# A change to a kernel

A Trainium2 kernel in raw Bass. Each change is traced through the code before it is run; then its result is given, and at the end why.

## The inputs

From the reference program:

~~~python
kernel_name = 'mk_gnn_ffn_d2_gnn_r32_ca5d2a'
~~~

The reference program's inputs, by name, type and shape:

~~~text
x: float32 [3125, 256]
src: int32 [50000]
dst: int32 [50000]
edge_weight: float32 [50000]
L0_gnn_weight: float32 [256, 256]
L0_ffn_router_w: float32 [8, 256]
L0_ffn_w1: float32 [8, 682, 256]
L0_ffn_w2: float32 [8, 256, 682]
L0_ffn_w3: float32 [8, 682, 256]
L1_gnn_W: float32 [256, 256]
L1_gnn_b: float32 [256]
L1_ffn_gamma: float32 [256]
L1_ffn_beta: float32 [256]
L1_ffn_Wr: float32 [256, 8]
L1_ffn_br: float32 [8]
L1_ffn_W1: float32 [8, 256, 512]
L1_ffn_b1: float32 [8, 512]
L1_ffn_W2: float32 [8, 512, 256]
L1_ffn_b2: float32 [8, 256]
~~~

## The kernel

This version passes the check below. Parts that the changes do not touch are left out, as marked.

~~~python
import concourse.bass as bass
from concourse import mybir
from contextlib import ExitStack
FP32 = mybir.dt.float32
FP16 = mybir.dt.float16
BF16 = mybir.dt.bfloat16
I32 = mybir.dt.int32
ALU = mybir.AluOpType
ACT = mybir.ActivationFunctionType
AX = mybir.AxisListType
P = 128
NODES, C = 3125, 256
EDGES = 50000
NT = 26
FULL = NODES // P
REST = NODES - FULL * P
ROWS = NT * P
NB = FULL + 1
EC = 392
ELAST = EDGES - (P - 1) * EC
PADKEY = NT * P
NCH = 416
# ... lines 23 to 29 stand in the diff
DU = 14
E8 = 8
H0 = 682
H0C = 6
H0R = H0 - 5 * P
H1 = 512
TT = 56
# ... lines 37 to 42 stand in the diff
BIG = 3.0e38
HALF = H0 // 2
CLAMPED = "table() limits the offsets to those of the last tile or expert before they are stored"
class Chain:
    def __init__(self, eng, sem):
        self.eng, self.sem, self.n, self.i, self.per, self.start = eng, sem, 0, None, 0, 0
    def __call__(self, ins, wait=True):
# ... lines 50 to 53 left out
    def at(self):
# ... lines 55 to 57 left out
    def sync(self):
        self.eng.wait_ge(self.sem, self.at())
    def loop(self, count, per, body, lo=0):
        if lo == 0:
            body(0)
            lo = 1
        entry = self.n
        with self.eng.Fori(lo, count) as i:
            self.n, self.i, self.per, self.start = 0, i, per, entry - lo * per
            body(i)
            assert self.n == per, (self.n, per)
            self.i, self.n = None, entry + (count - lo) * per
# ... lines 70 to 73 left out
def turns(eng, count, body, peel=1):
    for i in range(peel):
        body(i)
    with eng.Fori(peel, count) as i:
        body(i)
def gnn_moe_program(nc, x_in, src, dst, edge_weight, w_gnn0, router0, w1_0, w2_0, w3_0,
                    w_gnn1, b_gnn1, gamma, beta, wr1, br1, w1_1, b1_1, w2_1, b2_1, out):
    ctx = ExitStack()
    with ctx:
        def sb(name, shape, dt=FP32):
            return ctx.enter_context(nc.sbuf_tensor(name, shape, dt))
        def sem(name):
            return ctx.enter_context(nc.semaphore(name))
# ... lines 87 to 96 left out
        X = sb("X", [P, NT * C])
        A = sb("A", [P, NT * C])
        W = sb("W", [P, 34112])
        S = sb("S", [P, 6 * C])
        iota_f = sb("iota_f", [P, P])
        ident = sb("ident", [P, P])
        below = sb("below", [P, P])
        ones = sb("ones", [P, P])
        iota_h = sb("iota_h", [P, NCH], FP16)
# ... lines 106 to 110 left out
        goff = [goff_sb[0:1, :], goff_sb[32:33, :]]
# ... lines 112 to 116 left out
        small = sb("small", [P, 192])
# ... lines 118 to 121 left out
        ps = ctx.enter_context(nc.psum_tensor("ps", [P, 8, 512], FP32))
# ... lines 123 to 125 left out
        exp_out = S[:, 0:2 * C].rearrange("p (s c) -> p s c", s=2)
        def earr(k):
            return X[:, k * EC:(k + 1) * EC]
        key_f, low_f, oth_f, wh_f, wm_f, wl_f, lane_f, chunk_f, pos_f, t1_f, t2_f = [earr(k) for k in range(11)]
        key_i, oth_i, t1_i, t2_i = [earr(k).bitcast(I32) for k in range(11, 15)]
        w_f = earr(15)
# ... lines 132 to 145 stand in the diff
        LB = LO + SU * 2 * 64
        Lb = A[:, LB:LB + SU * 4 * 64].bitcast(BF16).rearrange("p (s k n) -> p s k n", s=SU, k=4)
        low_oh = S[:, 0:DU * 64].bitcast(BF16).rearrange("p (s n) -> p s n", s=DU)
        tile_oh = S[:, DU * 64:DU * 64 + DU * NT // 2].bitcast(BF16).rearrange("p (s n) -> p s n", s=DU)
        ZW = NCH // 4
        zero = A[:, NT * C - ZW:NT * C]
        raw13 = A[:, 0:2 * 1536].rearrange("p (w j c) -> p w j c", w=2, j=H0C)
        raw2 = A[:, 3072:3072 + 2 * H0].rearrange("p (m h) -> p m h", m=2)
        W13N = 2 * 2 * H0
        W2N = H0C * C
        W13 = W[:, 0:E8 * W13N]
        W2 = W[:, E8 * W13N:E8 * (W13N + W2N)]
        wg0 = S[:, TP * C:TP * C + 2 * C].rearrange("p (k n) -> p k n", k=2)
        rwn = W[0:E8, E8 * (W13N + W2N) - C:E8 * (W13N + W2N)]
        rwT = sb("rwT", [P, 2, E8])
# ... lines 161 to 219 left out
        incl = small[:, 32:58]
        padn = small[:, 64:90]
# ... lines 222 to 226 left out
        const_ready = sem("const_ready")
        dve_step = sem("dve_step")
        act_step = sem("act_step")
        pool_step = sem("pool_step")
        x_half_loaded = [sem(f"x_half{h}_loaded") for h in range(2)]
        x_loaded = sem("x_loaded")
        wg0_loaded = sem("wg0_loaded")
# ... lines 234 to 243 left out
        token_ready = sem("token_ready")
        kept_loaded = sem("kept_loaded")
# ... lines 246 to 252 stand in the diff
        ffn1_loaded = sem("ffn1_loaded")
        small_mm_in = sem("small_mm_in")
        small_mm_out = sem("small_mm_out")
# ... lines 256 to 267 left out
        proj = [{n: sem(f"proj{k}_{n}") for n in ("xn", "tr", "xt", "mm", "ev")} for k in range(4)]
# ... lines 269 to 274 left out
        xs_loaded = [[sem(f"xs{m}_loaded{s}") for s in range(2)] for m in range(2)]
        ys_stored = [[sem(f"ys{m}_stored{s}") for s in range(2)] for m in range(2)]
        y_gathered = [[sem(f"y{m}_gathered{s}") for s in range(TP)] for m in range(2)]
        comb_used = [sem(f"comb{m}_used") for m in range(2)]
        out_done = sem("out_done")
        block = ctx.enter_context(nc.Block())
        NI = NT // 2
# ... lines 282 to 290 left out
        def in_registers(engine, row, lo, n, most):
            part = row[0:1, lo:lo + n] if isinstance(lo, int) else row[0:1, bass.ds(lo, n)]
# ... lines 293 to 295 left out
        def load_edges(eng, arr, vec, done):
            eng.dma_start(arr[0:P - 1, :], vec[0:(P - 1) * EC].rearrange("(p t) -> p t", t=EC)).then_inc(done, 16)
            eng.dma_start(arr[P - 1:P, 0:ELAST], vec[(P - 1) * EC:EDGES].rearrange("(p t) -> p t", p=1)).then_inc(done, 16)
        @block.sync
        def _(sp):
            sp.dma_start(x3[:, 0:NI, :], x_in[0:NI * P, :].rearrange("(t p) c -> p t c", p=P)).then_inc(x_half_loaded[0], 16)
            sp.dma_start(x3[:, NI:FULL, :], x_in[NI * P:FULL * P, :].rearrange("(t p) c -> p t c", p=P)).then_inc(x_half_loaded[1], 16)
            sp.wait_ge(const_ready, 1)
            sp.dma_start(x3[0:REST, FULL, :], x_in[FULL * P:NODES, :]).then_inc(x_half_loaded[1], 16)
            sp.dma_start(wg0, w_gnn0.rearrange("(k p) n -> p k n", p=P)).then_inc(wg0_loaded, 16)
            sp.dma_start(rwn, router0).then_inc(wg0_loaded, 16)
# ... lines 307 to 313 left out
                def turn(i, halves=2):
                    for h in range(halves):
                        q = TP * i + 2 * h
                        sp.wait_ge(ready, q + 2)
                        sp.nop(nofuse=True)
                        sp.dma_start(rows[:, q:q + 2, :] if isinstance(q, int) else rows[:, bass.ds(q, 2), :],
                                     from_slots[:, 2 * h:2 * h + 2, :]).then_inc(done[h], 16)
                turns(sp, FT, turn)
                turn(FT, TR // 2)
            store_tiles(support_t, ot, proj[0]["ev"], support_out)
            for h in range(2):
                sp.wait_ge(placed[0][h], 64 * (CP // 8))
            sp.wait_ge(sort_mm, EC - CP)
# ... lines 327 to 333 left out
            sp.wait_ge(hops_added[0], NCH)
# ... lines 335 to 339 left out
            def mixture(m):
                yr = y_t[m].rearrange("(t p) c -> t p c", p=P)
                def store(q, s):
                    sp.wait_ge(ffn[m]["ys"], q + 1)
                    sp.nop(nofuse=True)
                    row = yr[q, :, :] if isinstance(q, int) else yr[bass.ds(q, 1), :, :].rearrange("t p c -> (t p) c")
                    sp.dma_start(row, ys[:, s, :]).then_inc(ys_stored[m][s], 16)
# ... lines 347 to 389 left out
        def _(pool):
# ... lines 391 to 400 left out
            def at(ap, lo, n):
                return ap[:, lo:lo + n] if isinstance(lo, int) else ap[:, bass.ds(lo, n)]
            def hop(h):
                edges = idx_s[0 if h == 0 else 1]
                rows = hop_rows[h]
                def turn(i):
                    for half in range(2):
                        g0 = i * GU + 8 * half
                        after(pool, hops_mm[h], g0 - 8)
                        st = istage[:, 8 * half:8 * half + 8]
                        stage((st, at(edges, g0, 8)))
                        for g in range(8):
                            pool.indirect_dma_start(rows[:, 8 * half + g, :], None, tables[h],
                                                    bass.IndirectOffsetOnAxis(ap=st[:, g:g + 1], axis=0)
                                                    ).then_inc(row_gathered[8 * half + g], 16)
                pch.loop(HT, 2, turn)
            def place(k, places, words, count, n):
                def turn(i):
                    for half in range(2):
                        place_group(k, places, words, i * 2 * n + n * half, half, n, i * (16 * n))
                pch.loop(count, 4, turn)
            def place_group(k, places, words, c0, half, n, done_before):
# ... lines 423 to 427 left out
                for g in range(n):
                    pool.indirect_dma_start(sorted_t[k], bass.IndirectOffsetOnAxis(ap=st[:, g:g + 1], axis=0),
                                            pst[:, g, :], None).then_inc(placed[k][half], 16)
# ... lines 431 to 434 left out
                def turn(i):
                    st = istage[:, 16:18]
                    for s in range(2):
                        after(pool, xs_loaded[m][s], i * 16)
                    stage((st, at(token_of, 2 * i, 2)))
                    for s in range(2):
                        if not (isinstance(i, int) and i == 0):
                            pool.wait_ge(ffn[m]["tx"], 2 * i + (s - 1))
                            pool.nop(nofuse=True)
                        pool.indirect_dma_start(xs[:, s, :], None, xn_t,
                                                bass.IndirectOffsetOnAxis(ap=st[:, s:s + 1], axis=0)
                                                ).then_inc(xs_loaded[m][s], 16)
                        if m == 0:
                            place_group(1, place1A, words1A, i * 2 * GP + (PRE * 2 * (GP + 1) + GP * s), s, GP,
                                        i * (16 * GP) + 16 * PRE * (GP + 1))
# ... lines 450 to 453 left out
                def turn(i, halves=2):
                    for h in range(halves):
                        t = TP * i + 2 * h
                        after(pool, comb_used[m], t - 2)
                        st = istage[:, 20 + 4 * h:24 + 4 * h].rearrange("p (k s) -> p k s", k=2)
                        stage((st, gath_i[:, :, t:t + 2] if isinstance(t, int) else gath_i[:, :, bass.ds(t, 2)]))
                        for s in range(2):
                            for k in range(2):
                                pool.indirect_dma_start(yg[:, 2 * h + s, k, :], None, y_t[m],
                                                        bass.IndirectOffsetOnAxis(ap=st[:, k, s:s + 1], axis=0)
                                                        ).then_inc(y_gathered[m][2 * h + s], 16)
# ... lines 465 to 490 left out
        def _(pe):
            def project(k, rhs, n):
                sm = proj[k]
                def product(q, s):
                    pe.wait_ge(sm["xt"], q + 1)
                    after(pe, sm["ev"], q - (TP - 1))
                    for b in range(2):
                        last = nc.tensor.matmul(ps[:, TP + s, 0:n], xT[k][:, s, b * P:(b + 1) * P], rhs[:, b, :],
                                                start=(b == 0), stop=(b == 1))
                    last.then_inc(sm["mm"], 1)
                def turn(i, tiles=TP):
                    for s in range(tiles):
                        q = TP * i + s
                        pe.wait_ge(sm["xn"], q + 1)
                        after(pe, sm["xt"], q - (TP - 1))
                        for b in range(2):
                            last = nc.tensor.transpose(ps[:, s, b * P:(b + 1) * P], xn[k][:, s, b * P:(b + 1) * P], ident[:, :])
                        last.then_inc(sm["tr"], 1)
                    if not (isinstance(i, int) and i == 0):
                        for s in range(TP):
                            product(TP * (i - 1) + s, s)
                turns(pe, FT, turn, peel=2)
# ... lines 513 to 529 stand in the diff
                    for t in range(NB):
                        last = nc.tensor.matmul(ps[:, 6, 0:TT], inv_lane[:, t, :], inv_tile[:, t, :],
# ... lines 532 to 539 stand in the diff
                            n = P if j < 5 else H0R
                            last = nc.tensor.transpose(ps[:, 2 * b + j // 4, (j % 4) * P:(j % 4) * P + n],
# ... lines 542 to 547 stand in the diff
                    for mb in range(2):
                        last = nc.tensor.transpose(ps[0:n, 4 + j // 2, j % 2 * C + mb * P:j % 2 * C + (mb + 1) * P],
# ... lines 550 to 559 stand in the diff
                    q = SU * i + s
                    pe.wait_ge(sort_onehot, q + 1)
                    pe.wait_ge(sort_weighted, q + 1)
                    start = isinstance(i, int) and s == 0
                    for j in range(5):
                        piece = Lh[:, s, j, :] if j < 2 else Lb[:, s, j - 1, :]
                        last = nc.tensor.matmul(ps[:, j, 0:NCH], piece, oc[:, s, :],
                                                start=start, stop=not start, skip_group_check=True)
                    last.then_inc(sort_mm, 1)
            def hop(h):
                rows, oh = hop_rows[h], hop_oh[h]
                def turn(i):
                    for g in range(GU):
                        q = GU * i + g
                        pe.wait_ge(row_gathered[g], i * 16 + (16 * HT * h + 16))
                        pe.wait_ge(hops_oh[h], q + 1)
                        after(pe, hops_added[h], q - 3)
                        nc.tensor.matmul(ps[:, g % 4, 0:C], oh[:, g % 4, :], rows[:, g, :],
# ... lines 578 to 585 stand in the diff
            def mixture(m):
                sm = ffn[m]
                nj = H0C if m == 0 else 4
                def rows_of(j):
                    return H0R if (m == 0 and j == 5) else P
                def turn_x(q, s, i):
                    pe.wait_ge(xs_loaded[m][s], i * 16 + 16)
                    for b in range(2):
                        last = nc.tensor.transpose(ps[:, 6, b * P:(b + 1) * P], xs[:, s, b * P:(b + 1) * P], ident[:, :])
                    last.then_inc(sm["tx"], 1)
                def turn_h(q):
                    pe.wait_ge(sm["hh"], q + 1)
                    for j in range(nj):
                        n = rows_of(j)
                        last = nc.tensor.transpose(ps[0:n, 4 + j // 4, (j % 4) * P:(j % 4 + 1) * P], hh[:, j * P:j * P + n], ident[:, :])
                    last.then_inc(sm["th"], 1)
                def up(q, e):
                    pe.wait_ge(sm["fT"], q + 1)
                    if m == 0:
                        for part in range(4):
                            for b in range(2):
                                at = b * 2 * H0 + part * HALF
                                last = nc.tensor.matmul(ps[:, part, 0:HALF], fT[:, b * P:(b + 1) * P],
                                                        W13[:, bass.ds(e * W13N + at, HALF)], start=(b == 0), stop=(b == 1))
                        last.then_inc(sm["h"], 1)
                    else:
                        for b in range(2):
                            last = nc.tensor.matmul(ps[:, 0, :], fT[:, b * P:(b + 1) * P],
                                                    W1b[:, bass.ds(e * (2 * H1) + b * H1, H1)], start=(b == 0), stop=(b == 1))
                        last.then_inc(sm["h"], 1)
                def down(q, e, count=None):
# ... lines 617 to 619 left out
                    if count is not None:
                        pe.wait_ge(counted_onehot, count + 1)
# ... lines 622 to 624 left out
                    for j in range(nj):
                        n = rows_of(j)
                        last = nc.tensor.matmul(ps[:, 7, 0:C], hT[0:n, j * P:(j + 1) * P],
                                                w[0:n, bass.ds(e * n_w + j * C, C)], start=(j == 0), stop=(j == nj - 1))
                    last.then_inc(sm["y"], 1)
                def expert(q):
                    return in_registers(ON_PE, eoff, q, 1, E8 - 1)[0]
                def turn(i):
                    for s in range(2):
                        q = 2 * i + s
                        turn_x(q, s, i)
                        if not (isinstance(i, int) and s == 0):
                            turn_h(q - 1)
                        up(q, expert(q))
                        if not (isinstance(i, int) and s == 0):
                            down(q - 1, expert(q - 1), i if m == 0 and s == 1 else None)
                turns(pe, TT // 2, turn)
                turn_h(TT - 1)
                down(TT - 1, expert(TT - 1))
            pe.wait_ge(raw_copied, 12 * E8)
            turns(pe, (EC - CP) // SU, sort_columns)
# ... lines 646 to 652 stand in the diff
            pe.wait_ge(gnn1_loaded, 16 * 8)
            for b in range(2):
                for mb in range(2):
                    last = nc.tensor.transpose(ps[:, b, mb * P:(mb + 1) * P], wgn[:, mb, b * P:(b + 1) * P], ident[:, :])
            last.then_inc(small_mm_out, 1)
            hop(1)
            hop(2)
# ... lines 660 to 666 stand in the diff
            mixture(1)
        @block.scalar
        def _(act):
            AF = nc.scalar.activation
            def project(k, evacuate):
                sm = proj[k]
                def evacuation(q, s, n):
                    act.wait_ge(sm["mm"], q + 1)
                    after(act, support_out[s // 2], n * 16)
                    AF(ot[:, s, :], ps[:, TP + s, 0:C], ACT.Copy).then_inc(sm["ev"], 1)
                def turn(i, tiles=TP):
                    for s in range(tiles):
                        q = TP * i + s
                        act.wait_ge(sm["tr"], q + 1)
                        after(act, sm["mm"], q - (TP - 1))
                        if k == 3:
                            scale_shift(xT[k][:, s, :], ps[:, s, 0:C]).then_inc(sm["xt"], 1)
                        else:
                            AF(xT[k][:, s, :], ps[:, s, 0:C], ACT.Copy).then_inc(sm["xt"], 1)
                    if evacuate and not (isinstance(i, int) and i == 0):
                        for s in range(TP):
                            evacuation(TP * (i - 1) + s, s, i - 1)
                turns(act, FT, turn, peel=2)
                turn(FT, TR)
                if evacuate:
                    for s in range(TR):
                        evacuation(TP * FT + s, s, FT)
            def scale_shift(out_ap, in_ap):
                for b in range(2):
                    last = AF(out_ap[:, b * P:(b + 1) * P], in_ap[:, b * P:(b + 1) * P], ACT.Identity,
                              scale=gamT[:, b:b + 1], bias=betT[:, b:b + 1])
                return last
# ... lines 699 to 718 stand in the diff
                        for half in range(2):
                            n += 1
# ... lines 721 to 735 stand in the diff
                    act.wait_ge(sort_onehot_plain, q + 1)
                    after(act, sort_mm, q - SU + 1)
                    for j, part in enumerate((wh_f, wm_f, wl_f)):
                        last = AF(Lb[:, s, 1 + j, :], Lb[:, s, 0, :], ACT.Copy, scale=col(part, q + CP))
                    last.then_inc(sort_weighted, 1)
            turns(act, (EC - CP) // SU, weigh)
            def mixture(m):
                sm = ffn[m]
                def transposed_x(q):
# ... lines 745 to 747 left out
                    else:
                        AF(fT, ps[:, 6, 0:C], ACT.Copy).then_inc(sm["fT"], 1)
                def transposed_h(q):
                    act.wait_ge(sm["th"], q + 1)
                    if m == 0:
                        AF(hT[:, 0:512], ps[:, 4, :], ACT.Copy)
                        AF(hT[:, 512:640], ps[:, 5, 0:P], ACT.Copy)
                        AF(hT[0:H0R, 640:768], ps[0:H0R, 5, P:2 * P], ACT.Copy).then_inc(sm["hT"], 1)
                    else:
                        AF(hT[:, 0:512], ps[:, 4, :], ACT.Copy).then_inc(sm["hT"], 1)
                def nonlinear(q):
                    if m == 0:
                        act.wait_ge(sm["h"], q + 1)
                        for part in range(2):
                            AF(sil[:, part * HALF:(part + 1) * HALF], ps[:, part, 0:HALF], ACT.Silu).then_inc(sm["act"], 1)
# ... lines 763 to 765 left out
                def turn(i):
                    for s in range(2):
                        q = 2 * i + s
                        transposed_x(q)
                        if not (isinstance(i, int) and s == 0):
                            transposed_h(q - 1)
                        nonlinear(q)
                turns(act, TT // 2, turn)
                transposed_h(TT - 1)
            root(2)
            project(1, False)
# ... lines 777 to 783 stand in the diff
            AF(dinv[:, :], dinv2[:, :], ACT.Sqrt)
            root(4)
            project(2, False)
            act.wait_ge(dve_to_act, 5)
            def exps(i):
                for s in range(2):
                    t = 2 * i + s
                    after(act, act_step, t)
                    AF(exp_out[:, s, :], tile(a3, t), ACT.Exp, bias=col(rstd, t), accum_out=col(dinv2, t)).then_inc(act_step, 1)
            turns(act, NI, exps)
            act.wait_ge(act_step, 1 + NT)
# ... lines 795 to 800 left out
        @block.vector
        def _(dve):
# ... lines 803 to 808 stand in the diff
                ch.sync()
                for t in range(NI):
                    ch(V.bn_aggr(mv[:, NI * half + t, :], stats[:, t, :]), wait=False)
                ch.sync()
            def inverse_root(k):
# ... lines 814 to 821 stand in the diff
                inverse_root(k)
            def normalise(t, out_ap, scale):
                return V.tensor_scalar(out_ap, tile(x3, t), mv_mean(t), col(scale, t), ALU.subtract, ALU.mult)
            def mv_mean(t):
                return mv[:, bass.ds(t, 1), 0:1].rearrange("p a b -> p (a b)") if not isinstance(t, int) else mv[:, t, 0:1]
            ch(V.memset(small[:, :], 0.0), wait=False)
            ch(V.memset(x3[:, FULL:NT, :], 0.0))
            V.memset(zero, 0.0).then_inc(const_ready, 1)
            V.memset(ones[:, :], 1.0).then_inc(const_ready, 1)
            dve.wait_ge(pool_step, 3)
            V.tensor_scalar(ident[:, :], iota_f[:, :], pcol[:, :], None, ALU.is_equal).then_inc(const_ready, 1)
            V.tensor_scalar(below[:, :], iota_f[:, :], pcol[:, :], None, ALU.is_gt).then_inc(const_ready, 1)
            layernorm_stats(1, x_half_loaded)
            def give(i, tiles=TP):
                for s in range(tiles):
                    q = TP * i + s
                    after(dve, proj[0]["tr"], q - (TP - 1))
                    normalise(q, xn[0][:, s, :], rstd).then_inc(proj[0]["xn"], 1)
            turns(dve, FT, give)
            give(FT, TR)
            def padded_ends(n, bits):
                ch(V.tensor_scalar(i1[:, 0:n], ps[:, 7, 32:32 + n], float((1 << bits) - 1), None, ALU.add))
                ch(V.tensor_scalar(i2[:, 0:n], i1[:, 0:n], bits, bits, ALU.arith_shift_right, ALU.logical_shift_left))
                ch(V.tensor_copy(padn[:, 0:n], i2[:, 0:n]))
# ... lines 846 to 855 stand in the diff
                ch(V.tensor_scalar(low_i, key, P - 1, None, ALU.bitwise_and))
                ch(V.tensor_copy(tile_out, tile_i), wait=False)
                ch(V.tensor_scalar(low_out, low_i, 1.0, None, ALU.add))
            def running(b, key, bucket, first, oh_t, scan_t, pos):
                ch(V.tensor_scalar(oh_t, key, bucket, None, ALU.is_equal))
# ... lines 861 to 871 stand in the diff
            V.memset(oth_i, 0).then_inc(edges_cleared, 1)
            dve.wait_ge(edges_loaded[0], 96)
            split_key(key_i, low_f, key_f, t2_i, t1_i)
            ch(V.tensor_scalar(oth_f, oth_i, -float(MID), None, ALU.add), wait=False)
            for b in range(NB):
# ... lines 877 to 879 left out
            V.memset(pos_f, 0.0).then_inc(small_mm_in, 1)
            bf = t1_i.bitcast(BF16)[:, 0:EC]
            for n, part in enumerate((wh_f, wm_f, wl_f)):
                ch(V.tensor_copy(bf, w_f if n == 0 else t1_f))
                ch(V.tensor_copy(part, bf))
                if n < 2:
                    ch(V.tensor_tensor(t1_f, w_f if n == 0 else t1_f, part, ALU.subtract))
            for n, part in enumerate((low_f, oth_f, w_f)):
# ... lines 888 to 898 stand in the diff
            dve.wait_ge(raw_transposed, 11 * E8)
            def sort_columns(i):
                for s in range(SU):
                    q = SU * i + s
                    c = q + CP
                    after(dve, sort_mm, q - SU + 1)
                    V.tensor_scalar(Lb[:, s, 0, :], iota_h[:, 0:P], col(lane_f, c), None, ALU.is_equal).then_inc(sort_onehot_plain, 1)
                    V.tensor_scalar(oc[:, s, :], iota_h[:, :], col(chunk_f, c), None, ALU.is_equal)
# ... lines 907 to 913 stand in the diff
            ch(V.scalar_tensor_tensor(idx_s[0][:, :], back0[:, :, 1], float(MID), ps[:, 1, 0:NCH], ALU.add, ALU.add), wait=False)
            ch(V.tensor_tensor(wgt_s[:, :], back0[:, :, 2], ps[:, 4, 0:NCH], ALU.add))
            ch(V.tensor_tensor(wgt_s[:, :], wgt_s[:, :], ps[:, 3, 0:NCH], ALU.add))
            V.tensor_tensor(wgt_s[:, :], wgt_s[:, :], ps[:, 2, 0:NCH], ALU.add).then_inc(sort_ready[0], 1)
# ... lines 918 to 921 left out
            def hop(h):
# ... lines 923 to 938 left out
                def turn(i, beside=()):
                    for g in range(GU):
                        q = GU * i + g
                        if g % 8 == 0:
                            offs = offsets_of(q)
                        onehot(q, g)
                        if not (isinstance(i, int) and i == 0 and g < 2):
                            add(q - 2, (g - 2) % GU, offs[g % 8])
                        if g in beside:
                            beside[g](i)
# ... lines 949 to 961 left out
                dve.wait_ge(hops_added[h], NCH)
# ... lines 963 to 969 left out
            def second_count(n):
                def count(i):
                    b = 5 * i - 5 + n
                    ch(V.tensor_scalar(tb1, key1, iota_f[:, bass.ds(b, 1)], None, ALU.is_equal, ALU.add,
                                       accum_out=cnt[:, bass.ds(b, 1)]))
                return count
# ... lines 976 to 985 stand in the diff
            def second_places(i):
                a_i, b_i = ta1.bitcast(I32), tb1.bitcast(I32)
# ... lines 988 to 990 left out
                ch(V.scalar_tensor_tensor(pos1, b_i, float(NCH), a_i, ALU.mult, ALU.add))
                ch(V.tensor_scalar(ta1, iota_h[:, 0:EC], float(SLOTS - (P - 1) * NCH + 1), None, ALU.add))
# ... lines 993 to 999 stand in the diff
            dve.wait_ge(x_loaded, 32)
            V.scalar_tensor_tensor(X[:, :], A[:, :], 0.0, X[:, :], ALU.max, ALU.add).then_inc(relu_added, 1)
            dve.wait_ge(relu_added, 1)
            def route_project(k):
                m = 0 if k == 1 else 1
                def turn(i, tiles=TP):
                    for s in range(tiles):
                        q = TP * i + s
                        after(dve, proj[k]["tr"], q - (TP - 1))
                        if s % 2 == 0:
                            after(dve, xn_stored[m][s // 2], i * 16)
                        normalise(q, xn[k][:, s, :], rstd).then_inc(proj[k]["xn"], 1)
                    if not (isinstance(i, int) and i == 0):
                        take(TP * (i - 1), TP)
                def take(q, n):
                    dve.wait_ge(proj[k]["mm"], q + n)
                    dstt = lg[:, bass.ds(q, n), :] if not isinstance(q, int) else lg[:, q:q + n, :]
                    got = ps[:, TP:TP + n, 0:E8]
                    if k == 1:
                        V.tensor_copy(dstt, got).then_inc(proj[k]["ev"], n)
                    else:
                        V.tensor_tensor(dstt, got, br_s.rearrange("p (a e) -> p a e", a=1).to_broadcast([P, n, E8]),
                                        ALU.add).then_inc(proj[k]["ev"], n)
# ... lines 1023 to 1025 left out
                dve.wait_ge(proj[k]["ev"], NT)
            def bc(v):
                return v.rearrange("p (t a) -> p t a", a=1).to_broadcast([P, NT, E8])
            def masks(val, drop):
# ... lines 1030 to 1042 left out
                for k in range(2):
                    mk = MS[:, :, k * NT + FULL]
                    ch(V.tensor_scalar(v3[:, 0:1], pcol[:, :], float(REST), None, ALU.is_lt))
                    ch(V.tensor_scalar(mk, mk, v3[:, 0:1], None, ALU.mult))
# ... lines 1047 to 1053 stand in the diff
                    ch(V.tensor_tensor_scan(ft1, MS[:, e, :], MS[:, e, :], init[:, e:e + 1], ALU.add, ALU.max))
                    ch(V.tensor_tensor(ft1, ft1, MS[:, e, :], ALU.mult))
# ... lines 1056 to 1066 left out
                for k in range(2):
# ... lines 1068 to 1075 left out
                    V.tensor_tensor(inv_tile, inv_tile, spread(v1b[:, 0:NB], TT), ALU.mult).then_inc(token_onehots, 1)
# ... lines 1077 to 1081 left out
                V.tensor_scalar(token_of[:, :], ps[:, 6, 0:TT], float(MID), None, ALU.add).then_inc(token_ready, 1)
            def combine(m):
                def turn(i, tiles=TP):
                    for s in range(tiles):
                        t = TP * i + s
# ... lines 1087 to 1093 stand in the diff
            route_project(1)
            ch(V.tensor_reduce(v1, lg, AX.X, ALU.max))
            V.tensor_tensor(tb, lg, bc(v1), ALU.subtract).then_inc(dve_to_act, 1)
            dve.wait_ge(act_to_dve, 3)
            ch(V.tensor_reduce(v1, ta, AX.X, ALU.add))
# ... lines 1099 to 1107 left out
            def mixture(m):
                sm = ffn[m]
                def some(arr, lo, n):
                    part = arr[:, lo:lo + DU] if isinstance(lo, int) else arr[:, bass.ds(lo, DU)]
                    return part.rearrange("p (t a) -> p t a", a=1).to_broadcast([P, DU, n])
                def hidden(q):
                    if m == 0:
                        for part in range(2):
                            dve.wait_ge(sm["act"], q * 2 + (part + 1))
# ... lines 1117 to 1119 left out
                    else:
                        e = in_registers(ON_DVE, eoff, q, 1, E8 - 1)[0]
                        dve.wait_ge(sm["h"], q + 1)
                        V.tensor_tensor(sil[:, 0:H1], ps[:, 0, :], b1b[:, bass.ds(e * H1, H1)], ALU.add).then_inc(sm["bias"], 1)
                def result(q, s, i):
# ... lines 1125 to 1132 left out
                    else:
                        V.tensor_tensor(ys[:, s, :], ps[:, 7, 0:C], b2b[:, bass.ds(e * C, C)], ALU.add).then_inc(sm["ys"], 1)
                def turn(i):
                    if m == 0:
                        after(dve, sm["y"], 2 * i - 1)
                        V.tensor_tensor(low_oh, iota_h[:, 1:P + 1].rearrange("p (a n) -> p a n", a=1).to_broadcast([P, DU, P]),
                                        some(words1A[:, :, 0], i * DU, P), ALU.is_equal)
                        V.tensor_tensor(tile_oh, iota_h[:, 0:NT].rearrange("p (a n) -> p a n", a=1).to_broadcast([P, DU, NT]),
                                        some(key1A, i * DU, NT), ALU.is_equal).then_inc(counted_onehot, 1)
                    for s in range(2):
                        q = 2 * i + s
                        hidden(q)
                        if s == 1:
                            result(q - 1, 0, i)
                        elif not (isinstance(i, int) and i == 0):
                            result(q - 1, 1, i - 1)
# ... lines 1149 to 1153 left out
            dve.wait_ge(placed_back[1], 16)
            ch(V.tensor_scalar(low_s[1][:, :], back1[:, :, 0], -1.0, None, ALU.add), wait=False)
# ... lines 1156 to 1162 stand in the diff
                    t = 2 * i + s
                    ch(normalise(t, tile(a3, t), cnt), wait=False)
            loop(NI, 2, scaled)
            V.memset(v_signal, 0.0).then_inc(hop_start[1], 1)
            hop(1)
            def rescale(i):
                for s in range(2):
                    t = 2 * i + s
                    ch(V.tensor_scalar(tile(a3, t), tile(a3, t), col(dinv2, t), None, ALU.mult), wait=False)
# ... lines 1172 to 1174 left out
            def logits(i, tiles=TP):
                for s in range(tiles):
                    t = TP * i + s
                    after(dve, proj[2]["tr"], t - (TP - 1))
                    V.tensor_scalar(xn[2][:, s, :], tile(a3, t), col(dinv, t), None, ALU.mult).then_inc(proj[2]["xn"], 1)
# ... lines 1180 to 1182 left out
            def take_logits(t, s):
                dve.wait_ge(proj[2]["mm"], t + 1)
                ch(V.tensor_tensor(tile(a3, t), ps[:, TP + s, 0:C], bg, ALU.add))
                V.tensor_reduce(col(rstd, t), tile(a3, t), AX.X, ALU.max, negate=True).then_inc(proj[2]["ev"], 1)
# ... lines 1187 to 1191 left out
            dve.wait_ge(proj[2]["ev"], NT)
# ... lines 1193 to 1234 left out
~~~

## The check

Each version is built for the chip and then run in the instruction-level simulator with its race detector on. The run must end, and the outputs must be finite and agree with the reference within bounds. A version can fail by a data race, a semaphore race, a deadlock, NaN or inf, wrong values, a read of memory that it has not written, or a refusal by the build. The simulator fills memory that was never written with NaN and refuses most reads of bytes that still belong to an earlier tile. The race detector takes semaphore waits and drains, with what follows from them, as order. Queue order serves between TensorE's matmuls and transposes, except in the row-tile case below; on another engine it does not order a compute instruction's write after an earlier compute instruction's read, whatever the distance. It also counts as data races, when nothing orders them, two engines on one PSUM bank and 32-partition quadrant, reads included; two matmuls from different row tiles of one tiling mode into one bank and quadrant; and two Pool instructions in which different Q7 cores both read or both write the same 16 partitions, the cores being counted from each operand's start partition. A wait on an engine's compute instruction covers its earlier compute instructions. Most reads of SBUF or PSUM bytes last written under another tensor's name are refused, padding included.

## Change 1, to the kernel above

~~~diff
--- before.py
+++ after.py
@@ -23,7 +23,7 @@
 RANK_AT = 6
 GU = 16
 HT = NCH // GU
-CP = 184
+CP = 168
 SLOTS = P * NCH
 MID = 1600
 SU = 4
@@ -37,6 +37,7 @@
 TP = 4
 FT = NT // TP
 TR = NT - FT * TP
+FIRST = 3
 PRE = 4
 GP = (EC // (TT // 2) - 2) // 2
 EPS = 1e-5
@@ -132,14 +133,14 @@
         assert 16 * EC <= NT * C
         words0 = X[:, 11 * EC:11 * EC + 3 * CP].rearrange("p (t w) -> p t w", w=3)
         back0 = X[:, 0:3 * NCH].rearrange("p (t w) -> p t w", w=3)
-        gs0, gc0 = X[0:1, 8 * EC:8 * EC + NCH], X[0:1, 8 * EC + NCH:8 * EC + 2 * NCH]
+        behind0 = X[0:NB, 6 * EC:6 * EC + NCH]
         K0 = GU * C + 4 * P
         kept = X[:, K0:K0 + 4 * EC]
         words1 = kept[:, 0:2 * EC].rearrange("p (t w) -> p t w", w=2)
         place1 = kept[:, 2 * EC:3 * EC].bitcast(I32)
         key1 = kept[:, 3 * EC:4 * EC]
         ta1, tb1, pos1 = [S[:, k * EC:(k + 1) * EC] for k in range(3)]
-        gs1, gc1 = S[32:33, 0:NCH], S[32:33, NCH:2 * NCH]
+        behind1 = S[0:NB, 0:NCH]
         oc = A[:, 0:SU * NCH // 2].bitcast(BF16).rearrange("p (s n) -> p s n", s=SU)
         LO = SU * NCH // 2
         Lh = A[:, LO:LO + SU * 2 * 64].bitcast(FP16).rearrange("p (s k n) -> p s k n", s=SU, k=2)
@@ -246,7 +247,7 @@
         counted_onehot = sem("counted_onehot")
         edges_cleared = sem("edges_cleared")
         x_free = sem("x_free")
-        raw_loaded = sem("raw_loaded")
+        raw_loaded = [sem(f"raw_w{k}_loaded") for k in (1, 3, 2)]
         raw_transposed = sem("raw_transposed")
         raw_copied = sem("raw_copied")
         gnn1_loaded = sem("gnn1_loaded")
@@ -513,17 +514,13 @@
                 turn(FT, TR)
                 for s in range(TR):
                     product(TP * FT + s, s)
-            pe.wait_ge(const_ready, 4)
-            pe.wait_ge(wg0_loaded, 32)
-            project(0, wg0, C)
-            pe.wait_ge(proj[0]["ev"], NT)
-            for b in range(2):
-                last = nc.tensor.transpose(ps[:, 4, b * E8:(b + 1) * E8], rwn[:, b * P:(b + 1) * P], ident[0:E8, 0:E8])
-            last.then_inc(small_mm_out, 1)
             def prefix(k, n):
                 pe.wait_ge(small_mm_in, k)
                 nc.tensor.matmul(ps[:, 7, 0:n], below[:, :], cnt[:, 0:n], start=True, stop=True)
                 nc.tensor.matmul(ps[:, 7, 32:32 + n], ones[:, :], cnt[:, 0:n], start=True, stop=True).then_inc(small_mm_out, 1)
+            def buckets_behind(k, below_t):
+                pe.wait_ge(small_mm_in, k)
+                nc.tensor.matmul(ps[0:33, 6, 0:NCH], ones[0:NB, 0:33], below_t, start=True, stop=True).then_inc(small_mm_out, 1)
             def invert(m):
                 for k in range(2):
                     pe.wait_ge(token_onehots, 2 * m + k + 1)
@@ -532,8 +529,8 @@
                                                 start=(k == 0 and t == 0), stop=(k == 1 and t == NB - 1), skip_group_check=True)
                     last.then_inc(token_mm, 1)
             def prep(e):
-                pe.wait_ge(raw_loaded, e * 96 + 96)
                 for w in range(2):
+                    pe.wait_ge(raw_loaded[w], e * 32 + 32)
                     for b in range(2):
                         after(pe, raw_copied, e * 12 + 2 * b + (2 if w else -6))
                         for j in range(H0C):
@@ -542,6 +539,7 @@
                                                        raw13[0:n, w, j, b * P:(b + 1) * P], ident[0:n, 0:n])
                             if j == 3 or j == 5:
                                 last.then_inc(raw_transposed, 1)
+                pe.wait_ge(raw_loaded[2], e * 16 + 16)
                 after(pe, raw_copied, e * 12)
                 for j in range(H0C):
                     n = P if j < 5 else H0R
@@ -550,10 +548,21 @@
                                                    raw2[:, mb, j * P:j * P + n], ident[:, :])
                     if j % 2:
                         last.then_inc(raw_transposed, 1)
+            pe.wait_ge(const_ready, 4)
+            prep(0)
+            pe.wait_ge(wg0_loaded, 32)
+            pe.wait_ge(raw_copied, 12)
+            project(0, wg0, C)
+            pe.wait_ge(proj[0]["ev"], NT)
+            for b in range(2):
+                last = nc.tensor.transpose(ps[:, 4, b * E8:(b + 1) * E8], rwn[:, b * P:(b + 1) * P], ident[0:E8, 0:E8])
+            last.then_inc(small_mm_out, 1)
             pe.wait_ge(act_step, 1)
-            prep(0)
+            for e in range(1, FIRST):
+                prep(e)
             prefix(1, NB)
-            with pe.Fori(1, E8) as e:
+            buckets_behind(2, behind0)
+            with pe.Fori(FIRST, E8) as e:
                 prep(e)
             def sort_columns(i):
                 for s in range(SU):
@@ -578,8 +587,10 @@
                                          start=True, stop=True).then_inc(hops_mm[h], 1)
                 if h == 0:
                     turns(pe, RANK_AT, turn)
-                    prefix(2, NB)
-                    with pe.Fori(RANK_AT, HT) as i:
+                    prefix(3, NB)
+                    turn(RANK_AT)
+                    buckets_behind(4, behind1)
+                    with pe.Fori(RANK_AT + 1, HT) as i:
                         turn(i)
                 else:
                     turns(pe, HT, turn)
@@ -646,7 +657,7 @@
             hop(0)
             pe.wait_ge(act_step, 1)
             project(1, rwT, E8)
-            prefix(3, E8)
+            prefix(5, E8)
             invert(0)
             pe.wait_ge(routed, 1)
             mixture(0)
@@ -660,7 +671,7 @@
             pe.wait_ge(wgT_ready, 1)
             project(2, wgT, C)
             project(3, wr_s, E8)
-            prefix(4, E8)
+            prefix(6, E8)
             invert(1)
             pe.wait_ge(routed, 2)
             pe.wait_ge(ffn1_loaded, 16 * (2 * E8 + 2))
@@ -699,20 +710,20 @@
             def root(k):
                 act.wait_ge(dve_to_act, k)
                 AF(rstd[:, :], rstd[:, :], ACT.Sqrt).then_inc(act_to_dve, 1)
-            root(1)
-            project(0, True)
-            act.wait_ge(small_mm_out, 1)
-            AF(rwT[:, :, :].rearrange("p k e -> p (k e)"), ps[:, 4, 0:2 * E8], ACT.Copy).then_inc(act_step, 1)
-            def prep(e):
-                if not isinstance(e, int):
-                    act.wait_ge(raw_transposed, e * 11)
-                    act.nop(nofuse=True)
-                for w, t in ((0, w1_0), (1, w3_0)):
+            def load_raw(part, e):
+                if part < 2:
+                    t = (w1_0, w3_0)[part]
                     tv = t[e, :, :] if isinstance(e, int) else t[bass.ds(e, 1), :, :].rearrange("a h c -> (a h) c")
-                    act.dma_start(raw13[:, w, 0:5, :], tv[0:5 * P, :].rearrange("(j p) c -> p j c", p=P)).then_inc(raw_loaded, 16)
-                    act.dma_start(raw13[0:H0R, w, 5, :], tv[5 * P:H0, :]).then_inc(raw_loaded, 16)
-                tv = w2_0[e, :, :] if isinstance(e, int) else w2_0[bass.ds(e, 1), :, :].rearrange("a c h -> (a c) h")
-                act.dma_start(raw2, tv.rearrange("(m p) h -> p m h", p=P)).then_inc(raw_loaded, 32)
+                    act.dma_start(raw13[:, part, 0:5, :], tv[0:5 * P, :].rearrange("(j p) c -> p j c", p=P)).then_inc(raw_loaded[part], 16)
+                    act.dma_start(raw13[0:H0R, part, 5, :], tv[5 * P:H0, :]).then_inc(raw_loaded[part], 16)
+                else:
+                    tv = w2_0[e, :, :] if isinstance(e, int) else w2_0[bass.ds(e, 1), :, :].rearrange("a c h -> (a c) h")
+                    act.dma_start(raw2, tv.rearrange("(m p) h -> p m h", p=P)).then_inc(raw_loaded[2], 16)
+            def prep(e, last=False):
+                def next_raw(part):
+                    if not last:
+                        act.nop(nofuse=True)
+                        load_raw(part, e + 1)
                 n = 0
                 for w in range(2):
                     for b in range(2):
@@ -721,15 +732,30 @@
                             width = 512 if half == 0 else H0 - 512
                             at = b * 2 * H0 + w * H0 + half * 512
                             act.wait_ge(raw_transposed, e * 11 + n)
-                            AF(W13[:, bass.ds(e * W13N + at, width)] if not isinstance(e, int) else W13[:, at:at + width],
+                            if n % 4 == 0:
+                                next_raw(w)
+                            AF(W13[:, bass.ds(e * W13N + at, width)] if not isinstance(e, int) else W13[:, e * W13N + at:e * W13N + at + width],
                                ps[:, 2 * b + half, 0:width], ACT.Copy).then_inc(raw_copied, 1)
                 for j0, j1, r, bank, at in ((0, 2, P, 4, 0), (2, 4, P, 5, 0), (4, 5, P, 6, 0), (5, 6, H0R, 6, C)):
                     n += at == 0
                     width = (j1 - j0) * C
                     act.wait_ge(raw_transposed, e * 11 + n)
-                    AF(W2[0:r, bass.ds(e * W2N + j0 * C, width)] if not isinstance(e, int) else W2[0:r, j0 * C:j0 * C + width],
+                    if j0 == 4:
+                        next_raw(2)
+                    AF(W2[0:r, bass.ds(e * W2N + j0 * C, width)] if not isinstance(e, int) else W2[0:r, e * W2N + j0 * C:e * W2N + j0 * C + width],
                        ps[0:r, bank, at:at + width], ACT.Copy).then_inc(raw_copied, 1)
-            turns(act, E8, prep)
+            for part in range(3):
+                load_raw(part, 0)
+            prep(0)
+            root(1)
+            project(0, True)
+            act.wait_ge(small_mm_out, 1)
+            AF(rwT[:, :, :].rearrange("p k e -> p (k e)"), ps[:, 4, 0:2 * E8], ACT.Copy).then_inc(act_step, 1)
+            for e in range(1, FIRST):
+                prep(e)
+            with act.Fori(FIRST, E8 - 1) as e:
+                prep(e)
+            prep(E8 - 1, last=True)
             def weigh(i):
                 for s in range(SU):
                     q = SU * i + s
@@ -777,7 +803,7 @@
             act.wait_ge(dve_to_act, 3)
             AF(ta, tb, ACT.Exp).then_inc(act_to_dve, 1)
             mixture(0)
-            act.wait_ge(small_mm_out, 5)
+            act.wait_ge(small_mm_out, 7)
             AF(wgT[:, 0, :], ps[:, 0, 0:C], ACT.Copy)
             AF(wgT[:, 1, :], ps[:, 1, 0:C], ACT.Copy).then_inc(wgT_ready, 1)
             act.wait_ge(dve_to_act, 4)
@@ -803,6 +829,7 @@
             V = nc.vector
             ch = Chain(dve, dve_step)
             loop = ch.loop
+            MID_TURN = -(-NI // TP)
             def half_stats(half):
                 for t in range(NI):
                     ch(V.bn_stats(stats[:, t, :], x3[:, NI * half + t, :]), wait=False)
@@ -814,8 +841,8 @@
                 V.tensor_scalar(rstd[:, :], mv[:, :, 1], EPS, None, ALU.add).then_inc(dve_to_act, 1)
                 dve.wait_ge(act_to_dve, k)
                 ch(V.reciprocal(rstd[:, :], rstd[:, :]))
-            def layernorm_stats(k, loaded=None):
-                for half in range(2):
+            def layernorm_stats(k, loaded=None, first=0):
+                for half in range(first, 2):
                     if loaded:
                         dve.wait_ge(loaded[half], 16 + 16 * half)
                     half_stats(half)
@@ -846,10 +873,14 @@
                 ch(V.tensor_tensor_scan(incl[:, 0:n], padn[:, 0:n], padn[:, 0:n], 0.0, ALU.add, ALU.max))
                 ch(V.tensor_tensor(init[:, 0:n], incl[:, 0:n], padn[:, 0:n], ALU.subtract))
                 ch(V.tensor_tensor(init[:, 0:n], init[:, 0:n], ps[:, 7, 0:n], ALU.add))
-            def table(starts, count, n, width, ends, row=0):
+            def offsets_begin(below_t):
+                ch(V.tensor_tensor(padn[0:NB, 0:NB], incl[0:NB, 0:NB], ident[0:NB, 0:NB], ALU.mult))
+                ch(V.tensor_reduce(small[0:NB, 188:189], padn[0:NB, 0:NB], AX.X, ALU.add))
+                V.tensor_scalar(below_t, iota_h[0:NB, 0:NCH], float(P), small[0:NB, 188:189], ALU.mult, ALU.is_ge).then_inc(small_mm_in, 1)
+            def table(starts, count, n, width, ends):
                 ch(V.memset(count, 0.0))
                 for b in range(n):
-                    ch(V.scalar_tensor_tensor(count, starts, incl[row:row + 1, b:b + 1], count, ALU.is_ge, ALU.add))
+                    ch(V.scalar_tensor_tensor(count, starts, incl[0:1, b:b + 1], count, ALU.is_ge, ALU.add))
                 ch(V.tensor_scalar(count, count, float(ends), float(width), ALU.min, ALU.mult))
             def split_key(key, low_out, tile_out, low_i, tile_i):
                 ch(V.tensor_scalar(tile_i, key, 7, None, ALU.arith_shift_right), wait=False)
@@ -861,11 +892,9 @@
                 ch(V.tensor_tensor_scan(scan_t, oh_t, oh_t, first, ALU.add, ALU.max))
                 ch(V.tensor_tensor(scan_t, oh_t, scan_t, ALU.mult))
                 ch(V.tensor_tensor(pos, pos, scan_t, ALU.add))
-            def offsets(k, gs, gc, row):
-                ch(V.tensor_scalar(gs, iota_h[row:row + 1, 0:NCH], float(P), None, ALU.mult))
-                table(gs, gc, NB, C, NB - 1, row)
+            def offsets(k, row):
                 ch(V.memset(goff[k][:, 0:2], 0), wait=False)
-                ch(V.tensor_copy(goff[k][:, 2:NCH + 2], gc))
+                ch(V.tensor_scalar(goff[k][:, 2:NCH + 2], ps[row:row + 1, 6, 0:NCH], float(NB - 1), float(C), ALU.min, ALU.mult))
             dve.wait_ge(proj[0]["xn"], NT)
             V.memset(key_i, PADKEY)
             V.memset(w_f, 0.0)
@@ -888,11 +917,14 @@
                 ch(V.tensor_copy(words0[:, :, n], part[:, 0:CP]), wait=False)
             dve.wait_ge(small_mm_out, 2)
             padded_ends(NB, 7)
+            offsets_begin(behind0)
             for b in range(NB):
                 running(b, key_f, float(b), init[:, b:b + 1], t1_f, t2_f, pos_f)
             ch(V.tensor_scalar(t1_i, pos_f, -1.0, None, ALU.add))
             ch(V.tensor_scalar(t2_i, t1_i, P - 1, None, ALU.bitwise_and), wait=False)
             ch(V.tensor_scalar(t1_i, t1_i, 7, None, ALU.arith_shift_right))
+            dve.wait_ge(small_mm_out, 3)
+            offsets(0, 0)
             ch(V.tensor_copy(lane_f, t2_i), wait=False)
             ch(V.tensor_copy(chunk_f, t1_i))
             V.scalar_tensor_tensor(t2_i, lane_f, float(NCH), chunk_f, ALU.mult, ALU.add).then_inc(ranked[0], 1)
@@ -907,7 +939,6 @@
                     V.tensor_scalar(Lh[:, s, 0, :], iota_h[:, 0:P], col(lane_f, c), col(low_f, c), ALU.is_equal, ALU.mult)
                     V.tensor_scalar(Lh[:, s, 1, :], iota_h[:, 0:P], col(lane_f, c), col(oth_f, c), ALU.is_equal, ALU.mult).then_inc(sort_onehot, 1)
             turns(dve, (EC - CP) // SU, sort_columns)
-            offsets(0, gs0, gc0, 0)
             dve.wait_ge(sort_mm, EC - CP)
             dve.wait_ge(placed_back[0], 16)
             ch(V.scalar_tensor_tensor(low_s[0][:, :], back0[:, :, 0], -1.0, ps[:, 0, 0:NCH], ALU.add, ALU.add), wait=False)
@@ -976,10 +1007,12 @@
             def second_counted(i):
                 V.memset(pos1, 0.0).then_inc(small_mm_in, 1)
             def second_ends(i):
-                dve.wait_ge(small_mm_out, 3)
+                dve.wait_ge(small_mm_out, 4)
                 padded_ends(NB, 7)
+                offsets_begin(behind1)
             def second_rank(n):
                 def rank(i):
+                    dve.wait_ge(small_mm_out, 5)
                     b = 2 * i - 2 * (RANK_AT + 1) + n
                     running(b, key1, iota_f[:, bass.ds(b, 1)], init[:, bass.ds(b, 1)], ta1, tb1, pos1)
                 return rank
@@ -993,7 +1026,7 @@
                 ch(V.scalar_tensor_tensor(tb1, key1, float(NT), ta1, ALU.is_equal, ALU.mult))
                 V.tensor_tensor(place1, pos1, tb1, ALU.add).then_inc(ranked[1], 1)
             def second_offsets(i):
-                offsets(1, gs1, gc1, 32)
+                offsets(1, 32)
             hop(0)
             dve.wait_ge(kept_stored, 16)
             V.memset(x3[:, FULL:NT, :], 0.0).then_inc(x_reloaded, 1)
@@ -1047,7 +1080,7 @@
                     ch(V.memset(MS[:, :, k * NT + NT - 1], 0.0))
             def places(m):
                 V.tensor_reduce(cnt[:, 0:E8], MS, AX.X, ALU.add).then_inc(small_mm_in, 1)
-                dve.wait_ge(small_mm_out, 4 + 2 * m)
+                dve.wait_ge(small_mm_out, 6 + 2 * m)
                 padded_ends(E8, 7)
                 ch(V.memset(fpos, 0.0))
                 for e in range(E8):
@@ -1087,7 +1120,13 @@
                         dve.wait_ge(y_gathered[m][s], i * 32 + 32)
                         ch(V.scalar_tensor_tensor(tile(x3, t), yg[:, s, 0, :], col(gate[:, 0, :], t), tile(x3, t), ALU.mult, ALU.add))
                         V.scalar_tensor_tensor(tile(x3, t), yg[:, s, 1, :], col(gate[:, 1, :], t), tile(x3, t), ALU.mult, ALU.add).then_inc(comb_used[m], 1)
-                loop(FT, TP, turn)
+                if m == 0:
+                    loop(MID_TURN, TP, turn)
+                    dve.wait_ge(comb_used[m], MID_TURN * TP)
+                    half_stats(0)
+                    loop(FT, TP, turn, lo=MID_TURN)
+                else:
+                    loop(FT, TP, turn)
                 turn(FT, TR)
                 dve.wait_ge(comb_used[m], NT)
             layernorm_stats(2)
@@ -1156,7 +1195,7 @@
             V.tensor_copy(idx_s[1][:, :], back1[:, :, 1]).then_inc(sort_ready[1], 1)
             ch(V.reciprocal(dinv2[:, :], dinv2[:, :]))
             combine(0)
-            layernorm_stats(4)
+            layernorm_stats(4, first=1)
             ch(V.tensor_tensor(cnt, rstd[:, :], dinv[:, :], ALU.mult))
             def scaled(i):
                 for s in range(2):
~~~

### Trace

1. The hunks in order.
- CP 184→168 changes the trip counts of place and sort.
- FIRST = 3 is new.
- gs/gc go. behind0 = X[0:25, 2352:2768] and behind1 = S[0:25, 0:416] come.
- raw_loaded becomes three semaphores.
- PE: the opening moves down, and `buckets_behind` writes `ps[0:33, 6, 0:416]` and raises small_mm_out. prep waits per weight. prep(0) comes before the projection, and prep(1), prep(2) come before prefix(1). The Fori starts at 3.
- hop(0): prefix(3), turn 6, buckets_behind(4).
- Later prefixes become 5 and 6.
- ACT: load_raw prefetches; prep takes integer experts at their own offsets; prep(0) moves before root(1). The wgT wait becomes 7.
- DVE: layernorm_stats gains first; offsets_begin is added; offsets reads bank 6, row 0 or 32. The offsets call moves before lane_f. second_ends waits 4, second_rank waits 5, places waits 6+2m. combine(0) is split around half_stats(0).

2. CP. EC-CP = 224, so `(EC - CP) // SU` = 56 trips with no remainder. `64 * (CP // 8)` = 64*21 fits 21 turns, each raising a half's semaphore by 64 when n is 4; the call of place is in left-out lines. words0 occupies 504 columns from 11*EC and shrinks, so it meets nothing new.

3. Counts on small_mm_out. The rwn transpose gives 1, prefix(1) 2, buckets 3, prefix(3) 4, buckets 5, prefix(5) 6, the wgn transposes 7, prefix(6) 8. Waits: ACT 1, DVE 2, 3, 4, 5, 6 (m=0), ACT 7, DVE 8 (m=1). On small_mm_in: pos_f 1, offsets_begin 2, pos1 3, offsets_begin 4, places 5 and 6. All agree.

4. Does the prefetch overwrite raw data still being read? For w=0 the fourth transpose group makes n = 4, and `act.wait_ge(raw_transposed, e * 11 + n)` stands before `next_raw(w)`; for w=1 that is n = 8. For raw2, n goes 9, 10, 11, and `if j0 == 4` runs after the wait for e*11+11. PE waits e*32+32 per w and e*16+16: for e=0, 32/32/16; for e=3, 128/128/64; for e=7, 256/256/128. Only one expert's loads per part are outstanding, so no increment can be mistaken for another. The Fori 3..6 loads 4..7, and the last prep loads nothing. Closed by the wait before each nop.

5. prep(0) before the projection. ACT issues loads, prep(0), root(1); PE waits const_ready 4, runs prep(0), then `pe.wait_ge(raw_copied, 12)` before projecting. const_ready comes from DVE's ident and below before layernorm_stats(1), so there is no cycle. Whether xn[0], xT or ot share W or A with prep(0) lies in left-out lines.

6. offsets_begin operands. padn[0:25,0:25] = incl*ident; the row sum puts incl[b] on partition b; then below_t = (128*g >= incl[b]). ones[0:25, 0:33] sums that over b on 33 rows, which matches the old count. goff[0] starts at partition 0 and goff[1] at 32, matching rows 0 and 32. One PSUM input per DVE instruction is legal. `small[:, 188:189]` was zeroed by the opening memset; no printed view covers it.

7. behind0 covers lane_f and 24 columns of chunk_f. Both are rewritten only after `dve.wait_ge(small_mm_out, 3)`, so the PE's SBUF read is safe. behind1 covers ta1 and part of tb1; `dve.wait_ge(small_mm_out, 5)` in rank closes it.

8. Deadlock in hop(0)? PE finishes turns 0..5, does prefix(3), then turn 6 and buckets_behind(4). Matmul 111 needs hops_added 108; DVE, at g = 15 of turn 6, has added up to 109. Rank formula b = 2i-14+n puts the first rank in turn 7, after turn 6's one-hots. That order is workable; the table placing second_ends is left out. Bank 6 does not meet the hop's `g % 4` banks.

9. Bank 6 in the first sort. Is it free when buckets_behind(2) runs? prep writes `ps[0:n, 4 + j // 2, ...]`: for j = 4, 5 that is bank 6. ACT reads it back with `(4, 5, P, 6, 0), (5, 6, H0R, 6, C)`. The PE order is prep(1), prep(2), prefix(1), buckets_behind(2), prep(3).

10. Write after ACT's read: for expert 2, ACT copies bank 6 and brings raw_copied to 36. Before buckets_behind the PE's last raw_copied wait is prep(2)'s `after(pe, raw_copied, e * 12)`, value about 24, before its own W2 transposes. Then, behind prefix(1)'s own small_mm_in wait with k = 1, only `pe.wait_ge(small_mm_in, k)` with k = 2 stands. That increment is DVE's and follows DVE work and small_mm_out 2, a PE matmul; DVE waits on raw_transposed only later, at 11*E8, and on no raw_copied in the printed lines. So ACT's reads of partitions 0..31 and 32..63 of bank 6 and the new matmul's write are unordered.

11. The other side: DVE reads `ps[row:row + 1, 6, 0:NCH]` in `offsets(0, 0)`, after 25 turns of `running` and the lane arithmetic. Meanwhile PE enters `with pe.Fori(FIRST, E8)`. prep(3) waits for raw_loaded and for raw_copied up to 36, which ACT raises without any DVE wait in its printed prep. Its transposes at j = 4, 5 then write bank 6, columns 0..511, over the bucket counts. Nothing from DVE's read reaches PE: no semaphore is raised after offsets(0) that prep waits for. The old code used only bank 7 here, which prep never touches.

12. DVE has about a hundred long chained instructions between offsets_begin and that read, while prep(3) is a few dozen transposes with its raw data prefetched. The overwrite is therefore likely as well as unordered. The Trainium skill's PSUM page says that two engines touching one bank and quadrant at once is an error, reads included, and that software must guard it by semaphore.

13. Rest: combine(0) runs turns 0..3, 16 tiles, waits comb_used 16, takes statistics of tiles 0..12, then resumes at lo = 4. `entry - lo * per` keeps the chain count. layernorm_stats(4, first=1) does the second half. No fault in the printed lines.

14. Weighing. Steps 10 and 11 give accesses to bank 6 by PE against ACT and by PE against DVE that no wait orders. They hold on every schedule for the race detector and stand early in the run. Wrong offsets could follow from the overwrite, but the detector should meet the unordered access first. The forecast is a data race on PSUM bank 6.

Verdict before the run: it fails with a data race (chance of passing: 4 in 100).

### Result

The version failed with a data race.

~~~text
PsumBankConflict: PSUM bank conflict (core 0): PE WRITE(ps) and the earlier Activation READ(ps) both use PSUM bank 6, partitions 0-31, and nothing orders them: the earlier instruction is Activation instruction #110 and engine PE is only synchronized with Activation instructions through #99.
Prior Instruction I-4154 : ACT Activation wait:S[raw_transposed]>=33 out=[dt.float32@W_set+26176:[[34112, 42], [1, 256]]] in=[dt.float32@ps_set+3328:[[4096, 42], [1, 256]], 0, 1, 0] func=ActivationFunctionType.Copy  update:S[raw_copied]++1
Current Instruction I-1727 :  PE Matmult wait:S[small_mm_in]>=2 out=[dt.float32@ps_set+3072:[[4096, 33], [1, 416]]] in=[dt.float32@X_set+2352:[[6656, 25], [1, 416]], dt.float32@ones_set:[[128, 25], [1, 33]]] start_tensor_calc=True stop_tensor_calc=True tile_size=(32, 64) tile_position=(0, 0)  update:S[small_mm_out]++1
~~~

## Trying a fix

Steps 10 and 11 found it: ACT instruction #110, at `raw_transposed` 33, reads bank 6; PE knows ACT only through #99 when `buckets_behind(2)` writes. Bank 7, which `prep` avoids and DVE has finished reading before signalling, cures both this pair and DVE's later read against `prep(3)`.

~~~diff
--- before.py
+++ after.py
@@ -521,5 +521,5 @@
             def buckets_behind(k, below_t):
                 pe.wait_ge(small_mm_in, k)
-                nc.tensor.matmul(ps[0:33, 6, 0:NCH], ones[0:NB, 0:33], below_t, start=True, stop=True).then_inc(small_mm_out, 1)
+                nc.tensor.matmul(ps[0:33, 7, 0:NCH], ones[0:NB, 0:33], below_t, start=True, stop=True).then_inc(small_mm_out, 1)
             def invert(m):
                 for k in range(2):
@@ -895,5 +895,5 @@
             def offsets(k, row):
                 ch(V.memset(goff[k][:, 0:2], 0), wait=False)
-                ch(V.tensor_scalar(goff[k][:, 2:NCH + 2], ps[row:row + 1, 6, 0:NCH], float(NB - 1), float(C), ALU.min, ALU.mult))
+                ch(V.tensor_scalar(goff[k][:, 2:NCH + 2], ps[row:row + 1, 7, 0:NCH], float(NB - 1), float(C), ALU.min, ALU.mult))
             dve.wait_ge(proj[0]["xn"], NT)
             V.memset(key_i, PADKEY)
~~~

`padded_ends` reads both parts of bank 7 before `offsets_begin` raises `small_mm_in`, so overwriting them is ordered. `offsets(0, 0)` precedes the increment to 3 that `prefix(3)` awaits; the second read precedes `project(1)`. `prep`, the sort and the hop avoid bank 7, and no count changes. The remaining risk is a later fault in left-out lines: the hop's placement table, the owner of `small` column 188, or the split combine. Chance of passing: 83 in 100.

The patched version passed the check.

The run confirms that moving `buckets_behind` and its read to bank 7 cures both unordered pairs; the patched version was not run on a chip. It adds no wait, and the matmul overwrites the prefix sums in bank 7, which are already read. Bank 6 would need waits before the matmul and before `prep(3)`. The forecast that the second read precedes `project(1)` rested on the left-out hop table.

## Why change 1 failed

The deciding rule is the Trainium skill's PSUM page, with the check agreeing: accesses by two engines are guarded by semaphore per bank and quadrant, whatever the columns. Before the change only the prefix matmuls wrote PSUM from this helper code here, in bank 7, which `prep` never touches. A chip would be exposed to a collision, and more likely to `prep(3)` overwriting the counts before DVE's late read (not run).

The trace in hindsight. Steps 9 and 10 decided it, with the very pair the message names.

Step 11 is false in "raw_copied up to 36": prep(3) reaches 3*12 + 2 + 2 = 40. Those increments still come from ACT alone, so the finding holds. Step 10 holds: 24 is the last such wait in order. The message's #99 reflects prep(2)'s earlier wait for 28.

Step 11's second fault, PE's prep(3) against DVE's read of the counts, is not named by the message. The patched version lacks it, since that read is now in bank 7.

Steps 5 and 8 rested partly on left-out lines: what shares W or A with prep(0), and where second_ends sits. The patched version keeps both orders, which settles those doubts as far as the check goes.

To carry over. When a new matmul takes a PSUM bank inside a stretch of pipelined work, list every other writer and reader of that bank and quadrant just before and just after it, and for each pair of accesses on two different engines find the wait that orders them, including the evacuation of the last tile before and the next tile's write before a late read.
